# A change to a kernel

A Trainium2 kernel in raw Bass. Each change is traced through the code before it is run; then its result is given, and at the end why.

## The inputs

From the reference program:

~~~python
kernel_name = 'mk_pixart_resid_d1_seqx_r8_bc4d80'
~~~

The reference program's inputs, by name, type and shape:

~~~text
x: float32 [16, 128, 128]
ctx_1024: float32 [16, 128, 128]
cond_1024: float32 [16, 128]
L0_xcond_fusion_W: float32 [128, 256]
L0_xcond_fusion_b: float32 [128]
L0_xcond_ln_gamma: float32 [128]
L0_xcond_ln_beta: float32 [128]
L0_ffn_Wq: float32 [128, 128]
L0_ffn_bq: float32 [128]
L0_ffn_Wk: float32 [128, 128]
L0_ffn_bk: float32 [128]
L0_ffn_Wv: float32 [128, 128]
L0_ffn_bv: float32 [128]
L0_ffn_Wo: float32 [128, 128]
L0_ffn_bo: float32 [128]
L0_ffn_router_w: float32 [128, 1]
L0_ffn_router_b: float32 [1]
L0_ffn_W1: float32 [4, 128, 512]
L0_ffn_b1: float32 [4, 512]
L0_ffn_W2: float32 [4, 512, 128]
L0_ffn_b2: float32 [4, 128]
L0_ffn_ln1_g: float32 [128]
L0_ffn_ln1_b: float32 [128]
L0_ffn_ln2_g: float32 [128]
L0_ffn_ln2_b: float32 [128]
~~~

## The kernel

This version passes the check below. Parts that the changes do not touch are left out, as marked.

~~~python
from contextlib import ExitStack
import concourse.bass as bass
from concourse import mybir
F32 = mybir.dt.float32
BF16 = mybir.dt.bfloat16
F32R = mybir.dt.float32r
I32 = mybir.dt.int32
U32 = mybir.dt.uint32
ALU = mybir.AluOpType
ACT = mybir.ActivationFunctionType
AX = mybir.AxisListType
P = 128
CHUNK = 512
TPC = CHUNK // P
LAYERS = 4
NHEAD = 16
HD = P // NHEAD
NE = 4
DFF = 512
# ... lines 20 to 23 left out
RSQRT_STEPS = ((0.7038757896311395, 1.6818510386049268), (0.50000015752812, 1.5000004725843))
VW = 32
R_COND, R_GAMMA, R_BETA, R_FB, R_BQ, R_BK, R_G1, R_B1LN, R_BV, R_B1 = 0, 4, 5, 6, 7, 8, 9, 10, 11, 12
NVEC = R_B1 + NE * FC
STEPS = 8
HALVES = 2
ROW = 2 * P + 4
PHASES = ((1, 5), (2, 4), (3, 10))
PAIRS = STEPS // 2
def build(nc, x, ctx_w, cond, fusion_w, fusion_b, ln_gamma, ln_beta, wq, bq, wk, bk, wv, bv, wo, bo,
          router_w, router_b, w1, b1, w2, b2, ln1_g, ln1_b, ln2_g, ln2_b, out):
    B, S, D = x.shape
# ... lines 36 to 38 left out
    SCALE = float(HD) ** -0.5
    with ExitStack() as stack:
        def sb(name, shape, dt=F32):
            return stack.enter_context(nc.sbuf_tensor(name, shape, dt))
        def sem(name):
            return stack.enter_context(nc.semaphore(name))
        scores = stack.enter_context(nc.psum_tensor("scores", [P, 4, 512], F32))
        bank = [scores[:, i, :] for i in range(4)]
        bank += [stack.enter_context(nc.psum_tensor(f"bank{i}", [P, 512], F32)) for i in range(4, 8)]
        x_rows = sb("x_rows", [P, NT, P])
        ident = sb("ident", [P, P])
        rw_s = sb("rw_s", [P, 1])
# ... lines 51 to 57 stand in the diff
        fwT = sb("fwT", [P, 2, P])
        vec_rows = sb("vec_rows", [NVEC, P])
        vec = sb("vec", [P, NVEC])
        wq_s, wk_s, wv_s, wo_s = (sb(n, [P, P]) for n in ("wq_s", "wk_s", "wv_s", "wo_s"))
        w1_s, w2_s = sb("w1_s", [P, NE * DFF]), sb("w2_s", [P, NE * DFF])
        rb_bc = sb("rb_bc", [P, 1])
# ... lines 64 to 67 left out
        with nc.sbuf_tensor("early", [P, 4, 4 * CHUNK], F32) as early:
            pass
        second_stacks = sb("second_stacks", [P, 2, NHEAD // 4, CHUNK], F32R)
        late = sb("late", [P, 2 * 4 * CHUNK])
# ... lines 72 to 83 left out
        neg_gamma, neg_beta = sb("neg_gamma", [P, 1]), sb("neg_beta", [P, 1])
        fus = sb("fus", [P, CHUNK])
        x1 = fus[:, :].rearrange("p (t c) -> p t c", c=P)
        xn = sb("xn", [P, TPC, P])
        xnb = sb("xnb", [P, 2, TPC, P])
        xnT = sb("xnT", [P, CHUNK])
# ... lines 90 to 95 stand in the diff
        def v_block(t, hh):
            at = (t * NHEAD + hh) * VW
            return v_z[:, at:at + VW]
        def v_dims(j):
            at = j * (VW + HD)
            return v_z[:, at:at + TPC * 4 * 4 * VW].rearrange("p (n y) -> p n y", y=4 * VW)[:, :, 0:HD]
        mneg = sb("mneg", [P, 2, 4, 32], BF16)
        mnegT = sb("mnegT", [P, 2, P], BF16)
        probs = sb("probs", [P, 2, NHEAD, P])
        max_banks, exp_banks = (scores[:, at:at + 2, :].rearrange("p i (j q) -> p i j q", q=P) for at in (0, 2))
        sums = sb("sums", [P, P])
        att = sb("att", [P, CHUNK])
# ... lines 108 to 117 left out
        def phase_of(i):
            return sum(at <= i for at in first_slot[1:])
# ... lines 120 to 122 left out
        k_spread, q_spread = (nc.dram_tensor(n, [NG - 1, NHEAD // 4, P, CHUNK], F32) for n in ("key_stacks", "query_stacks"))
# ... lines 124 to 130 left out
        before = sb("before", [P, NT + 1, NE])
# ... lines 132 to 149 left out
        hid = space[:, 0:1024].rearrange("p (i c) -> p i c", i=2)
        hidT = space[:, 1024:2048].rearrange("p (i c) -> p i c", i=2)
        space = h[1]
        xs = space[:, 0:512].rearrange("p (i c) -> p i c", i=4)
        acc = space[:, 512:1024].rearrange("p (i c) -> p i c", i=4)
        acc_st = space[:, 1024:1048].rearrange("p (i c) -> p i c", i=4)
# ... lines 156 to 168 stand in the diff
        tile_in = [sem(f"tile_in{i}") for i in range(NS)]
        scattered = [s[f"scattered{g}"] for g in range(NG)]
        def col(r):
            return vec[:, r:r + 1]
        def tiles(ap):
            return ap.rearrange("p (t c) -> p t c", c=P)
        def chunk_of(k):
            c = (k % STEPS) // 2
            return slice(c * CHUNK, (c + 1) * CHUNK)
# ... lines 178 to 186 left out
        def wait(eng, name, value):
            if not isinstance(value, int) or value > 0:
                eng.wait_ge(s[name], value)
        def token_stats(dve, ch, src, slot, first=0, between=None):
            for i in range(TPC):
                last = dve.bn_stats(st[:, slot, first + i, :], src(i))
# ... lines 193 to 196 left out
        class Coefficients:
# ... lines 198 to 214 left out
            def link(self, i):
# ... lines 216 to 235 left out
                if i < 11:
                    step, j = divmod(i - 5, 3)
                    half, one_and_half = RSQRT_STEPS[step]
# ... lines 239 to 247 left out
        def normalise(dve, dst, src, slot, first=0, between=None):
# ... lines 249 to 266 left out
        def _(sp):
            xr = x.rearrange("b s d -> s b d")
            r = 0
            for v in (cond[0:LAYERS, :], ln_gamma, ln_beta, fusion_b, bq, bk, ln1_g, ln1_b, bv,
                      b1.rearrange("e (c d) -> (e c) d", d=P)):
                v2 = v if len(v.shape) == 2 else v.rearrange("(o d) -> o d", o=1)
                if r == 0:
                    sp.dma_start(x_rows[:, 0:TPC, :], xr[:, 0:TPC, :]).then_inc(x_in[0], 16)
                    sp.dma_start(ctx_rows[:, :, :], ctx_w[0:LAYERS].rearrange("l h i -> h l i")).then_inc(s["ctx_in"], 16)
                sp.dma_start(vec_rows[r:r + v2.shape[0], :], v2).then_inc(s["vec_in"], 16)
                r += v2.shape[0]
            for c in range(1, NG):
                sp.dma_start(x_rows[:, TPC * c:TPC * (c + 1), :], xr[:, TPC * c:TPC * (c + 1), :]).then_inc(x_in[c], 16)
            sp.dma_start(fw_rows[:, :, :], fusion_w.rearrange("h (a i) -> h a i", a=2)).then_inc(s["fw_in"], 16)
            for t, w in ((wq_s, wq), (wk_s, wk), (wv_s, wv), (wo_s, wo)):
                sp.dma_start(t[:, :], w).then_inc(s["attw_in"], 16)
            for t, v in ((bo_bc, bo), (g2_bc, ln2_g), (b2ln_bc, ln2_b), (rb_bc, router_b)):
                sp.dma_start(t[:, :], v.rearrange("(o d) -> o d", o=1).to_broadcast([P, v.shape[0]])).then_inc(s["bc_in"], 16)
            sp.dma_start(rw_s[:, :], router_w).then_inc(s["rw_in"], 16)
            sp.dma_start(w1_s[:, :].rearrange("d (e f) -> d e f", e=NE), w1.rearrange("e d f -> d e f")).then_inc(s["w1_in"], 16)
            for e in range(NE):
                sp.dma_start(w2_s[:, e * DFF:(e + 1) * DFF].rearrange("f (c d) -> f c d", d=P),
                             w2[e].rearrange("(c f) d -> f c d", f=P)).then_inc(s["w2_in"], 16)
            sp.wait_ge(s["blank_r"], 1)
            sp.dma_start(table.ap().rearrange("(k p) c -> p k c", p=P),
                         blank[:, :].unsqueeze(1).to_broadcast([P, ROWS // P, ROW])).then_inc(s["blanked"], 16)
            sp.wait_ge(s["prep_T"], 1)
            sp.dma_start(b2_bc, b2.rearrange("(o e) d -> o (e d)", o=1).to_broadcast([P, NE * P])).then_inc(s["b12_in"], 16)
            sp.wait_ge(s["s_ready"], LAYERS * STEPS)
            sp.dma_start(b1_bc, b1.rearrange("(o e) f -> o (e f)", o=1).to_broadcast([P, NE * DFF])).then_inc(s["b12_in"], 16)
# ... lines 297 to 303 stand in the diff
                sp.dma_start(stacks[g % 2][:, :, :].bitcast(F32), dram.ap()[g - 1].rearrange("j p c -> p j c")).then_inc(s[into], 16)
            for g in range(1, NG):
                if g == 1:
                    sp.wait_ge(s["h_ready"], LAYERS * STEPS)
                else:
                    sp.wait_ge(s["st_p"], HALVES * TPC * (g - 1))
                spread_rows(g, k_spread, k_hi, k_lo, (0, 1), (2, 3), "k_hi_r", "k_lo_r", "k_out", "k_in", k_st)
                spread_rows(g, q_spread, q_hi, q_lo, (0, 2), (1, 3), "q_hi_r", "q_lo_r", "q_out", "q_in", q_st)
            for i in range(NS):
                b = phase_of(i)
                if i == first_slot[b]:
                    sp.wait_ge(s["steer_r"], b + 1)
                    for g in range(PHASES[b - 1][0] + 1 if b else 0, PHASES[b][0] + 1):
                        sp.wait_ge(scattered[g], 16 * TPC)
                row = sp.value_load(steer[0:1, 2, i:i + 1], min_val=0, max_val=ROWS - P)
                sp.dma_start(sorted_tile(i), table.ap()[bass.ds(row, P), :]).then_inc(tile_in[i], 16)
            sp.wait_ge(s["out_done"], 16 * NS)
        @block.gpsimd
        def _(pool):
            pool.memset(ident[:, :], 0.0).then_inc(s["ident_done"], 1)
            pool.memset(ident_bf[:, :], 0.0).then_inc(s["ident_done"], 1)
            pool.wait_ge(s["ident_done"], 2)
            for m in (ident[:, :], ident_bf[:, :]):
                pool.affine_select(out=m, in_=m, compare_op=ALU.not_equal, fill=1.0, base=0,
                                   pattern=[[-1, P]], channel_multiplier=1).then_inc(s["ident_done"], 1)
            pool.memset(blank[:, :], 1.0).then_inc(s["blank_r"], 1)
            pool.memset(minus_half[:, :], -0.5)
            pool.memset(a_buf[0][:, :, :, 0:1], 0.0).then_inc(s["pool_init"], 1)
            pool.memset(a_buf[1][:, :, :, P - 1:P], 0.0).then_inc(s["pool_init"], 1)
            pool.memset(mneg[:, :, :, :], 0.0).then_inc(s["pool_init"], 1)
            pool.memset(ones_z[:, :, :], 0.0).then_inc(s["pool_init"], 1)
# ... lines 335 to 343 left out
            def layer_norm(l, j):
# ... lines 345 to 352 left out
                pool.tensor_tensor(ln_sum[:, :, :], pair_st[:, slot, :, 1:3], pair_st[:, slot, :, 4:6],
                                   ALU.add).then_inc(s["ln_p"], 1)
                after(1)
                pool.tensor_tensor(var4, diff, diff, ALU.mult).then_inc(s["ln_p"], 1)
                after(2)
                pool.tensor_scalar(v, ln_sum[:, :, 1], 4.0 / P, 4.0 * EPS, ALU.mult, ALU.add).then_inc(s["ln_p"], 1)
                after(4)
                pool.tensor_tensor(v, v, var4, ALU.add).then_inc(s["ln_p"], 1)
# ... lines 361 to 366 left out
                pool.tensor_scalar(pair_co[:, slot, 0, :], r, -2.0, 1.0, ALU.mult, ALU.mult).then_inc(s["ln_p"], 1)
                pool.tensor_tensor(pair_co[:, slot, 1, :], ln_sum[:, :, 0], r, ALU.mult).then_inc(s["ln_p"], 1)
# ... lines 369 to 380 left out
            pool.wait_ge(s["pool_init"], 4)
            for j in range(4):
                pool.memset(ones_z[:, j, j * HD:(j + 1) * HD], 1.0).then_inc(s["pool_init"], 1)
# ... lines 384 to 402 left out
            def coefficients(n, slot):
                def after(i):
                    pool.wait_ge(s["norm_p"], LINKS * n + i)
                diff, v, var4, r = (norm_tmp[:, i, :] for i in range(4))
                pool.wait_ge(s["norm_st_r"], n + 1)
                pool.tensor_tensor(diff, norm_st[:, slot, :, 1], norm_st[:, slot, :, 4], ALU.subtract).then_inc(s["norm_p"], 1)
                pool.tensor_tensor(norm_sum[:, :, :], norm_st[:, slot, :, 1:3], norm_st[:, slot, :, 4:6],
                                   ALU.add).then_inc(s["norm_p"], 1)
                after(1)
                pool.tensor_tensor(var4, diff, diff, ALU.mult).then_inc(s["norm_p"], 1)
                after(2)
                pool.tensor_scalar(v, norm_sum[:, :, 1], 4.0 / P, 4.0 * EPS, ALU.mult, ALU.add).then_inc(s["norm_p"], 1)
                after(4)
                pool.tensor_tensor(v, v, var4, ALU.add).then_inc(s["norm_p"], 1)
                after(5)
                pool.tensor_tensor(r, v, minus_half[:, 0:TPC], ALU.pow).then_inc(s["norm_p"], 1)
                after(6)
                pool.tensor_scalar(norm_co[:, slot, 0, :], r, 2.0, 1.0, ALU.mult, ALU.mult).then_inc(s["norm_p"], 1)
                pool.tensor_tensor(norm_co[:, slot, 1, :], norm_sum[:, :, 0], r, ALU.mult).then_inc(s["norm_p"], 1)
                after(8)
                pool.sem_inc(s["norm_co_r"], 1)
            def residual(g):
                pool.wait_ge(s["xn_r"], g + 1)
                wait(pool, "r1_r", g - 1)
                pool.tensor_tensor(xnb[:, g % 2, :, :], xn[:, :, :], bo_bc[:, :].unsqueeze(1).to_broadcast([P, TPC, P]),
                                   ALU.add).then_inc(s["xnb_r"], 1)
            def skip_rows(g):
                pool.wait_ge(s["x1_r"], g + 1)
                pool.tensor_tensor(pay[:, TPC * g:TPC * g + TPC, P:2 * P], x1[:, :, :],
                                   b2ln_bc[:, :].unsqueeze(1).to_broadcast([P, TPC, P]), ALU.add).then_inc(s["x1b_r"], 1)
            def running_counts(g):
                pool.wait_ge(s["mask_r"], g + 1)
                for t in range(TPC * g, TPC * g + TPC):
                    wait(pool, "cum_r", t)
                    pool.tensor_tensor(before[:, t + 1, :], before[:, t, :], mask[:, t, :], ALU.add).then_inc(s["cum_r"], 1)
            def scatter_rows(g, first=0, last=TPC):
                pool.wait_ge(s["place_r"], g + 1)
                pool.wait_ge(s["xh1_r"], g + 1)
                pool.wait_ge(s["x1b_r"], g + 1)
# ... lines 442 to 467 left out
            def spread(p):
                pool.wait_ge(s["acc_r"], min(2 * p + 2, NS))
                wait(pool, "acc_rs_r", p)
                pool.tensor_scalar(acc_var[:, :], acc_mv[:, p % 4, :, 1], EPS, 1.0, ALU.add, ALU.mult).then_inc(s["acc_p"], 1)
# ... lines 472 to 474 left out
            def put(i):
                pool.wait_ge(s["o_r"], i + 1)
                rows = sorted_tile(i)
                pool.indirect_dma_start(out.rearrange("b s d -> (b s) d"),
                                        bass.IndirectOffsetOnAxis(rows[:, 2 * P:2 * P + 1].bitcast(U32), 0),
                                        rows[:, 0:P], None, bounds_check=NT * P - 1, oob_is_err=False).then_inc(s["out_done"], 16)
# ... lines 481 to 494 left out
        def _(pe):
            def turn(dst, src, n=P):
                return pe.transpose(dst, src, ident[0:n, 0:n])
            pe.wait_ge(s["ident_done"], 4)
# ... lines 499 to 501 left out
            last.then_inc(s["prep_T"], 1)
            pe.wait_ge(s["vec_in"], 16 * 10)
            turn(bank[1][:, 0:NVEC], vec_rows[:, :], NVEC).then_inc(s["prep_T"], 1)
            def turn_x(c):
                pe.wait_ge(s["x_norm"], c + 1)
                for t in range(TPC):
                    last = turn(rows_bank(c)[:, t * P:(t + 1) * P], n_buf[:, c, t, :])
                last.then_inc(s["x_rowsT"], 1)
            def gate_in(l, k, layer0=False):
                n = l * STEPS + k
                if layer0:
                    wait(pe, "b_r", n - 2)
                    pe.wait_ge(s["x_cols"], k // 2 + 1)
# ... lines 515 to 521 left out
            def to_rows(l, k):
                n, m = l * STEPS + k, l * PAIRS + k // 2
                if l == 0 and 0 <= k < 4:
                    pe.wait_ge(s["x_cols"], k + 1)
# ... lines 526 to 528 left out
                src = h[k % 2][:, chunk_of(k)]
                for t in range(TPC):
                    dst = rows_bank(k)[:, t * P:(t + 1) * P]
# ... lines 532 to 538 left out
            def to_cols(l, k):
                n = l * STEPS + k
                wait(pe, *norm_done(l, k))
                wait(pe, "h_ready", n)
                for t in range(TPC):
                    last = turn(cols_bank[:, t * P:(t + 1) * P], n_buf[:, k % 4, t, :])
                last.then_inc(s["cols_ready"], 1)
            turn_x(0)
            pe.wait_ge(s["prep_cols"], 2)
            def window(l, j, first=0, last=PAIRS, layer0=False):
# ... lines 549 to 551 left out
                if first <= j - 3 < last:
                    to_cols(l, 2 * j - 6)
# ... lines 554 to 557 left out
                if first <= j - 3 < last:
                    to_cols(l, 2 * j - 5)
            for j in range(PAIRS):
# ... lines 561 to 563 left out
                if j == 1:
                    pe.wait_ge(s["fw_in"], 16)
                    for a in range(2):
                        last = turn(bank[6][:, a * P:(a + 1) * P], fw_rows[:, a, :])
                    last.then_inc(s["prep_T"], 1)
                    pe.wait_ge(s["prep_cols"], 3)
            for l in range(1, LAYERS):
                for j in range(PAIRS):
# ... lines 572 to 578 stand in the diff
                pe.matmul(dst[:, :], fwT[:, 1, :], h[1][:, g * CHUNK:(g + 1) * CHUNK], start=False,
# ... lines 580 to 586 stand in the diff
            def turn_xn(g, dst=bank[7]):
                pe.wait_ge(s["xn_r"], g + 1)
                for t in range(TPC):
                    last = turn(dst[:, t * P:(t + 1) * P], xn[:, t, :])
                last.then_inc(s["xnT_p"], 1)
            def keys(g, dst=bank[7]):
                pe.wait_ge(s["xnT_s"], g + 1)
                pe.matmul(dst[:, :], wk_s[:, :], xnT[:, :], start=True, stop=True).then_inc(s["k_p"], 1)
# ... lines 595 to 614 stand in the diff
                    last = pe.matmul(dst[:, t * P:(t + 1) * P], xnT[:, t * P:(t + 1) * P], wv_s[:, :],
                                     start=True, stop=True)
                last.then_inc(s["v_p"], 1)
# ... lines 618 to 631 stand in the diff
                (g, t), (g1, t1) = divmod(n, TPC), divmod(n + 1, TPC)
                pe.wait_ge(s["mT_s"], n + 1)
                wait(pe, "exp_r", HALVES * n + h)
                if more:
                    pe.wait_ge(s["mx_r"], HALVES * (n + 1) + h)
                    if t1 == 0:
                        pe.wait_ge(s["k_in"], 16 * g1)
                        pe.wait_ge(s["q_in"], 16 * g1)
                for j in range(4):
# ... lines 641 to 651 stand in the diff
                                         start=False, stop=True)
                if more:
                    top.then_inc(s["sc_p"], 1)
                last.then_inc(s["st_p"], 1)
            def turn_shift(n):
                pe.wait_ge(s["mx_r"], HALVES * (n + 1))
                pe.matmul(max_banks[:, 0, 0, :], mneg[:, n % 2, :, :].rearrange("p i c -> p (i c)"), ident_bf[:, :],
                          start=True, stop=True).then_inc(s["mT_p"], 1)
            def weighted_values(n):
                g, t = divmod(n, TPC)
                pe.wait_ge(s["exp_r"], HALVES * (n + 1))
# ... lines 663 to 665 left out
                for half in range(2):
                    for j in range(4):
                        for i in range(4):
                            hh = 4 * i + j
                            last = pe.matmul(bank[4][32 * i:32 * i + 32, half * P:(half + 1) * P],
                                             ones_z[:, j, :] if half else v_block(t, hh),
                                             probs[:, n % 2, hh, :], start=(j == 0), stop=(j == 3))
# ... lines 673 to 693 left out
            def ranks(g):
                pe.wait_ge(s["mask_r"], g + 1)
                pe.wait_ge(s["cum_r"], TPC * (g + 1))
                at = TPC * g
                pe.matmul(bank[5][:, 8:24], low_tri[:, :], mask[:, TPC * g:TPC * g + TPC, :].rearrange("p t e -> p (t e)"),
                          start=True, stop=False)
                last = pe.matmul(bank[5][:, 8:24], ones_f[:, :], before[:, at:at + TPC, :].rearrange("p t e -> p (t e)"),
                                 start=False, stop=True)
                if g in [last_group for last_group, _ in PHASES]:
                    last = pe.matmul(bank[5][:, 32:32 + NE], ones_f[:, :], before[:, at + TPC, :], start=True, stop=True)
                last.then_inc(s["rank_p"], 1)
            to_rows(LAYERS - 1, STEPS - 2)
            pe.wait_ge(s["h_ready"], (LAYERS - 1) * STEPS + 2)
            pe.wait_ge(s["b_r"], LAYERS * STEPS)
            fusion(0, bank[0])
            to_cols(LAYERS - 1, STEPS - 6)
            to_rows(LAYERS - 1, STEPS - 1)
            to_cols(LAYERS - 1, STEPS - 5)
            turn_fusion(0, bank[1])
            to_cols(LAYERS - 1, STEPS - 4)
            to_cols(LAYERS - 1, STEPS - 3)
# ... lines 715 to 733 stand in the diff
                score_step(n, 0)
                if n == 0:
                    turn_fusion(1)
                if t == 1 and g < NG - 1:
                    keys(g + 1)
                if t == 2 and 1 <= g < NG - 1:
# ... lines 740 to 749 left out
                if t == 1 and g < NG - 1:
                    queries(g + 1)
# ... lines 752 to 757 left out
                if n + 1 < NT:
                    turn_shift(n + 1)
# ... lines 760 to 772 left out
            def hidden(i):
                at = chosen[i] = pe.value_load(steer[0:1, 0, i:i + 1], min_val=0, max_val=(NE - 1) * DFF)
# ... lines 775 to 786 left out
            def output(i):
                at = chosen.pop(i)
                dst = bank[(7, 4)[i % 2]][:, 0:P]
# ... lines 790 to 795 left out
                for c in range(FC):
                    last = pe.matmul(dst, hidT[:, i % 2, c * P:(c + 1) * P], w2_s[:, bass.ds(at + c * P, P)],
# ... lines 798 to 816 left out
                if i == 2:
                    router(NG - 1)
                if i == 3:
                    ranks(NG - 1)
        @block.scalar
        def _(act):
# ... lines 823 to 830 stand in the diff
            act.activation(vec[:, :], bank[1][:, 0:NVEC], ACT.Identity)
            act.activation(neg_gamma[:, :], bank[1][:, R_GAMMA:R_GAMMA + 1], ACT.Identity, scale=-1.0)
            act.activation(neg_beta[:, :], bank[1][:, R_BETA:R_BETA + 1], ACT.Identity, scale=-1.0)
            act.activation(gate_wT[:, :, P + 1], bank[1][:, R_COND:R_COND + LAYERS], ACT.Identity, scale=-1.0)
            act.activation(gate_wT[:, :, P], bank[1][:, R_COND:R_COND + LAYERS], ACT.Identity).then_inc(s["prep_cols"], 1)
            act.wait_ge(s["prep_cols"], 2)
            def x_cols(c):
                act.wait_ge(s["x_rowsT"], c + 1)
                act.activation(xT[:, c * CHUNK:(c + 1) * CHUNK], rows_bank(c)[:, :], ACT.Identity).then_inc(s["x_cols"], 1)
            def gates(l, k, layer0=False):
# ... lines 841 to 844 left out
                src = u_bank(k, layer0)[:, :]
                w = gate_wT[:, l]
                sign = 1.0 if layer0 else -1.0
                act.activation(keep_buf[:, i, :], src, ACT.Sigmoid, bias=w[:, P + 1:P + 2],
                               scale=-sign).then_inc(s["keep_r"], dirs)
                act.activation(src, src, ACT.Tanh, bias=w[:, P:P + 1], scale=sign).then_inc(s["gated"], dirs)
            def norm(l, k):
                wait(act, "coef", l * PAIRS + k // 2 + 1)
                wait(act, "cols_ready", l * STEPS + k - 3)
                slot, at = (k // 2) % PAIRS, TPC * (k % 2)
                for i in range(TPC):
                    last = act.activation(n_buf[:, k % 4, i, :], rows_bank(k)[:, i * P:(i + 1) * P], ACT.Identity,
                                          scale=pair_co[:, slot, 0, at + i:at + i + 1],
                                          bias=pair_co[:, slot, 1, at + i:at + i + 1])
                last.then_inc(s["n_act"], 1)
            def affine(l, k):
                wait(act, "cols_ready", l * STEPS + k + 1)
                act.activation(h[k % 2][:, chunk_of(k)], cols_bank[:, :], ACT.Identity,
                               scale=neg_gamma[:, :], bias=neg_beta[:, :]).then_inc(s["h_ready"], 1)
# ... lines 864 to 875 left out
            for j in range(PAIRS):
                window(0, j, layer0=True)
                for c in ((1, 2), (3,), (), ())[j]:
                    x_cols(c)
                if j == 1:
                    act.wait_ge(s["prep_T"], 3)
                    act.activation(fwT[:, :, :], bank[6][:, 0:2 * P].rearrange("p (a h) -> p a h", a=2),
                                   ACT.Identity).then_inc(s["prep_cols"], 1)
                if j == 3:
                    whole = v_z.shape[1] // P
                    act.activation(v_z[:, 0:whole * P].rearrange("p (n c) -> p n c", c=P), zeros.to_broadcast([P, whole, P]),
                                   ACT.Identity, scale=0.0).then_inc(s["vz_z"], 1)
                    act.activation(v_z[:, whole * P:], ident[:, 0:v_z.shape[1] - whole * P], ACT.Identity,
                                   scale=0.0).then_inc(s["vz_z"], 1)
            for l in range(1, LAYERS):
                for j in range(PAIRS):
                    window(l, j, first=-PAIRS)
            def fusion(g, src=bank[6]):
                act.wait_ge(s["fus_p"], g + 1)
                wait(act, "x1b_r", g)
                wait(act, "xn_r", g)
                act.activation(fus[:, :], src[:, :], ACT.Identity, scale=-1.0, bias=col(R_FB)).then_inc(s["fus_s"], 1)
            def xn_cols(g, src=bank[7]):
                act.wait_ge(s["xnT_p"], g + 1)
                wait(act, "v_p", g)
                act.activation(xnT[:, :], src[:, :], ACT.Identity).then_inc(s["xnT_s"], 1)
            def key_cols(g, src=bank[7]):
                act.wait_ge(s["k_p"], g + 1)
                wait(act, "k_out", 16 * 4 * (g - 1))
                act.activation(k_hi[:, :], src[:, :], ACT.Identity, bias=col(R_BK)).then_inc(s["k_hi_r"], 1)
            def query_cols(g, src=bank[6]):
# ... lines 907 to 920 stand in the diff
                if g == 0:
                    act.wait_ge(s["vz_z"], 2)
                for j in range(4):
                    src = bank[6][:, :].rearrange("p (n y) -> p n y", y=4 * HD)[:, :, j * HD:(j + 1) * HD]
                    last = act.activation(v_dims(j), src, ACT.Identity)
                last.then_inc(s["v_r"], 1)
            def shift_rows(n):
                act.wait_ge(s["mT_p"], n + 1)
                act.activation(mnegT[:, n % 2, :], max_banks[:, 0, 0, :], ACT.Identity).then_inc(s["mT_s"], 1)
# ... lines 930 to 937 stand in the diff
                               bias=col(R_B1LN)).then_inc(s["xaT_s"], 1)
            norm(LAYERS - 1, STEPS - 5)
            fusion(0, bank[0])
            affine(LAYERS - 1, STEPS - 6)
            norm(LAYERS - 1, STEPS - 3)
            affine(LAYERS - 1, STEPS - 5)
            affine(LAYERS - 1, STEPS - 4)
# ... lines 945 to 958 stand in the diff
            for n in range(NT):
                g, t = divmod(n, TPC)
                exp_half(n, 0)
                if t == 1 and g < NG - 1:
                    key_cols(g + 1)
# ... lines 964 to 970 left out
                if t == 1 and g < NG - 1:
                    query_cols(g + 1)
# ... lines 973 to 978 left out
            def tile_cols(i):
                act.wait_ge(s["xsT_p"], i + 1)
                wait(act, "y_p", i - 3)
                act.activation(xs[:, i % 4, :], bank[6][:, 0:P], ACT.Identity, scale=col(R_G1),
                               bias=col(R_B1LN)).then_inc(s["xs_r"], 1)
# ... lines 984 to 995 left out
        def _(dve):
# ... lines 997 to 999 left out
            def x_stats(chunks):
                for i, c in enumerate(chunks):
# ... lines 1002 to 1004 left out
            def x_norm(chunks, links):
                ch.then(links.finish())
                for i, c in enumerate(chunks):
                    normalise(dve, lambda t: n_buf[:, c, t, :], lambda t: x_rows[:, TPC * c + t, :],
                              2, TPC * i).then_inc(s["x_norm"], 1)
            for chunks in ((0,), (1, 2)):
                x_norm(chunks, x_stats(chunks))
            dve.wait_ge(s["pool_init"], 2)
            def masks():
                dve.wait_ge(s["ident_done"], 4)
                dve.reduce_sum(row32[:, :], ident[:, :].rearrange("p (i c) -> p c i", c=32),
# ... lines 1016 to 1027 stand in the diff
                wait(dve, "gated", n + dirs)
                wait(dve, "s_ready", n)
                dve.scalar_tensor_tensor(out=b_bank[:, :], in0=keep_buf[:, i, :], scalar=1.0, in1=u_bank(k, layer0)[:, :],
                                         op0=ALU.subtract, op1=ALU.mult).then_inc(s["b_r"], dirs)
            def scan(l, k, layer0=False):
                n, d = l * STEPS + k, k % 2
# ... lines 1034 to 1040 left out
                dve.tensor_tensor_scan(out_s, a, b, 0.0, ALU.mult, ALU.add).then_inc(s["s_ready"], 1)
# ... lines 1042 to 1048 left out
            def norm(l, k):
                wait(dve, "coef", l * PAIRS + k // 2 + 1)
                if l == 0 and k == 0:
                    dve.wait_ge(s["x_rowsT"], NG)
                wait(dve, "cols_ready", l * STEPS + k - 3)
                slot, at = (k // 2) % PAIRS, TPC * (k % 2)
# ... lines 1055 to 1059 left out
            def window(l, j, first=0, last=PAIRS, scans=True, layer0=False, side=None,
                       before_norm=no_link):
                rows, normed = first <= j - 1 < last, first <= j - 2 < last
# ... lines 1063 to 1092 left out
            class Norm:
# ... lines 1094 to 1101 left out
                def finish(self, ch, dst, name):
                    ch.then(self.co.finish())
                    normalise(dve, dst, self.src, 2).then_inc(s[name], 1)
            class SharedNorm:
                def __init__(self, n, slot, src):
                    self.n, self.slot, self.src = n, slot, src
                    for i in range(TPC):
                        last = dve.bn_stats(norm_st[:, slot, i, :], src(i))
                    last.then_inc(s["norm_st_r"], 1)
                def finish(self, dst, name):
                    dve.wait_ge(s["norm_co_r"], self.n + 1)
                    for i in range(TPC):
                        last = dve.tensor_scalar(dst(i), self.src(i), norm_co[:, self.slot, 0, i:i + 1],
                                                 norm_co[:, self.slot, 1, i:i + 1], ALU.mult, ALU.subtract)
                    last.then_inc(s[name], 1)
            def front_rows(g, fused=bank[7]):
                dve.wait_ge(s["fusT_p"], g + 1)
                x_g = x_rows[:, g * TPC:(g + 1) * TPC, :]
                dve.tensor_tensor(x1[:, :, :], tiles(fused[:, :]), x_g, ALU.add).then_inc(s["x1_r"], 1)
# ... lines 1121 to 1125 left out
            def finish_front(g, norm):
                wait(dve, "xnb_r", g)
                wait(dve, "xnT_p", g)
                norm.finish(xn_tile, "xn_r")
            window(LAYERS - 1, PAIRS, scans=False)
            front_rows(0, fused=bank[1])
# ... lines 1132 to 1142 stand in the diff
                dve.wait_ge(s["sc_p"], HALVES * n + h + 1)
                if h == 0:
                    wait(dve, "mT_p", n - 1)
                dve.tensor_reduce(mneg[:, n % 2, h::2, 0:4], max_banks, AX.X, ALU.max, negate=True).then_inc(s["mx_r"], 1)
            def attended(ch, n):
                g, t = divmod(n, TPC)
# ... lines 1149 to 1152 left out
                dve.tensor_tensor(att[:, t * P:(t + 1) * P], bank[4][:, 0:P], sums[:, :],
                                  ALU.mult).then_inc(s["att_r"], 1)
            def first_norm(g, n):
                dve.wait_ge(s["wo_p"], g + 1)
                dve.wait_ge(s["xnb_r"], g + 1)
                dve.tensor_tensor(r1[:, :, :], tiles(bank[5][:, :]), xnb[:, g % 2, :, :], ALU.add).then_inc(s["r1_r"], 1)
# ... lines 1159 to 1162 left out
            def route(ch, g):
                dve.wait_ge(s["key_p"], g + 1)
                ch.then(dve.tensor_scalar(key[:, :], bank[5][:, 0:TPC], rb_bc[:, :], None, ALU.add))
# ... lines 1166 to 1179 left out
            def steering(ch, b):
                n, at = PHASES[b][1], slice(first_slot[b], first_slot[b + 1])
# ... lines 1182 to 1184 left out
                if b:
                    dve.scalar_tensor_tensor(out=jump[:, :], in0=taken[:, 1:NE], scalar=float(REGION), in1=have[:, 0:NE - 1],
                                             op0=ALU.add, op1=ALU.subtract)
                    ch.then(dve.tensor_tensor(left[:, :], have[:, :], taken[:, :], ALU.subtract))
                else:
                    dve.tensor_scalar(jump[:, :], have[:, 0:NE - 1], -1.0, float(REGION), ALU.mult, ALU.add)
                    ch.then(dve.tensor_copy(left[:, :], have[:, :]))
                for e in range(1, NE - 1):
                    ch.then(dve.tensor_tensor(left[:, e:e + 1], left[:, e:e + 1], left[:, e - 1:e], ALU.add))
                ch.then(dve.tensor_tensor(past[:, 0:n, :], per_slot[0:1, 0:n, :],
                                          left[:, 0:NE - 1].unsqueeze(1).to_broadcast([1, n, NE - 1]), ALU.is_ge))
                ch.then(dve.tensor_tensor(shift[:, 0:n, :], past[:, 0:n, :],
                                          jump[:, :].unsqueeze(1).to_broadcast([1, n, NE - 1]), ALU.mult))
                dve.tensor_reduce(expert[:, 0:n], past[:, 0:n, :], AX.X, ALU.add)
                ch.then(dve.tensor_reduce(moved[:, 0:n], shift[:, 0:n, :], AX.X, ALU.add))
                if b:
                    dve.scalar_tensor_tensor(out=steer[:, 2, at], in0=moved[:, 0:n], scalar=taken[:, 0:1], in1=row0[0:1, 0:n],
                                             op0=ALU.add, op1=ALU.add)
                else:
                    dve.tensor_tensor(steer[:, 2, at], moved[:, 0:n], row0[0:1, 0:n], ALU.add)
                dve.tensor_scalar(steer[:, 0, at], expert[:, 0:n], float(DFF), None, ALU.mult)
                dve.tensor_scalar(steer[:, 1, at], expert[:, 0:n], float(P), None, ALU.mult).then_inc(s["steer_r"], 1)
                if b + 1 == len(PHASES):
                    return
                ch.then(dve.tensor_scalar(cut[:, b, 1:NE], left[:, 0:NE - 1], float(P * n), None, ALU.min))
                if b:
                    ch.then(dve.tensor_tensor(fresh[:, :], cut[:, b, 1:NE + 1], cut[:, b, 0:NE], ALU.subtract))
                    ch.then(dve.tensor_tensor(taken[:, :], taken[:, :], fresh[:, :], ALU.add))
                else:
# ... lines 1214 to 1227 stand in the diff
                if n + 1 < NT:
                    maxima(n + 1, 0)
                if n == 0:
                    front_rows(1)
                    front, norms = SharedNorm(0, 0, x1_tile), 1
                if t == 1 and g < NG - 1:
                    low_keys(g + 1)
# ... lines 1235 to 1238 left out
                if n + 1 < NT:
                    maxima(n + 1, 1)
# ... lines 1241 to 1245 left out
                if t == 1:
                    if g < NG - 1:
                        low_queries(g + 1)
# ... lines 1249 to 1265 left out
            def biased(i):
                at = chosen[i]
                dve.wait_ge(s["hid_p"], i + 1)
                wait(dve, "hidT_p", i - 1)
                dve.tensor_tensor(hid[:, i % 2, :], bank[i % 2][:, :], b1_bc[:, bass.ds(at * FC, DFF)], ALU.add).then_inc(s["hid_r"], 1)
            def gathered(ch, i):
                at = chosen.pop(i)
# ... lines 1273 to 1276 left out
            def finished(ch, i):
                dve.wait_ge(s["acc_rs_r"], i // 2 + 1)
                rows = sorted_tile(i)
# ... lines 1280 to 1282 left out
                dve.scalar_tensor_tensor(out=rows[:, 0:P], in0=acc[:, i % 4, :], scalar=acc_rs[:, i // 2 % 4, i % 2:i % 2 + 1],
                                         in1=rows[:, P:2 * P], op0=ALU.mult, op1=ALU.add).then_inc(s["o_r"], 1)
# ... lines 1285 to 1327 left out
~~~

## The check

Each version is built for the chip and then run in the instruction-level simulator with its race detector on. The run must end, and the outputs must be finite and agree with the reference within bounds. A version can fail by a data race, a semaphore race, a deadlock, NaN or inf, wrong values, a read of memory that it has not written, or a refusal by the build. The simulator fills memory that was never written with NaN and refuses most reads of bytes that still belong to an earlier tile.

## Change 1, to the kernel above

~~~diff
--- before.py
+++ after.py
@@ -51,7 +51,7 @@
         ident_bf = sb("ident_bf", [P, P], BF16)
         row32 = sb("row32", [P, 32])
         pick = sb("pick", [P, 4, P], BF16)
-        sel = sb("sel", [P, 4, NHEAD // 4, P], F32R)
+        own = sb("own", [P, 4])
         ctx_rows = sb("ctx_rows", [P, LAYERS, P])
         gate_wT = sb("gate_wT", [P, LAYERS, P + 2])
         fw_rows = sb("fw_rows", [P, 2, P])
@@ -90,6 +90,7 @@
         q_hi, q_lo, k_hi, k_lo = (sb(n, [P, CHUNK], F32R) for n in ("q_hi", "q_lo", "k_hi", "k_lo"))
         q_st, k_st = ([sb(n, [P, NHEAD // 4, CHUNK], F32R), second_stacks[:, i, :, :]]
                       for i, n in enumerate(("q_st", "k_st")))
+        q_own, k_cols = sb("q_own", [P, 4, CHUNK]), sb("k_cols", [P, CHUNK])
         v_z = sb("v_z", [P, TPC * NHEAD * VW + 3 * (VW + HD)])
         ones_z = sb("ones_z", [P, 4, VW])
         bv_cols = sb("bv_cols", [P, P])
@@ -156,13 +157,13 @@
         acc_mv = space[:, 1048:1064].rearrange("p (k i c) -> p k i c", k=4, i=2)
         acc_var, acc_rs = space[:, 1064:1066], space[:, 1066:1074].rearrange("p (k i) -> p k i", k=4)
         names = """x_in0 x_in1 x_in2 x_in3 ctx_in vec_in fw_in rw_in attw_in bc_in b12_in w1_in w2_in out_done
-        ident_done pool_init sel_z vz_z mask_done x_norm x_rowsT x_cols prep_T prep_cols
+        ident_done pool_init vz_z mask_done x_norm x_rowsT x_cols prep_T prep_cols
         u_ready keep_r gated b_r decay s_ready rows_ready st_r ln_p coef n_dve n_act cols_ready h_ready dve1
         fus_p fus_s fusT_p x1_r xn_r xnT_p xnT_s q_p q_hi_r q_lo_r k_p k_hi_r k_lo_r v_p v_r
-        ks_p ks_act qs_p qs_act xnb_r x1b_r norm_st_r norm_p norm_co_r
+        xnb_r x1b_r norm_st_r norm_p norm_co_r
         sc_p mx_r mT_p mT_s st_p exp_r pv_p att_r bv_c bvo_p bo_r wo_p r1_r xh1_r xh1T_p xaT_s key_p mask_r
         blank_r blanked consts cum_r rank_p place_r scattered0 scattered1 scattered2 scattered3 steer_r
-        k_out k_in q_out q_in
+        k0_r q0_r k_out k_in q_out q_in
         xsT_p xs_r hid_p hid_r hidT_p relu_r y_p acc_r acc_p acc_rs_r o_r dve2""".split()
         s = {n: sem(n) for n in names}
         x_in = [s[f"x_in{i}"] for i in range(NG)]
@@ -297,7 +298,7 @@
             def spread_rows(g, dram, whole, rest, whole_at, rest_at, whole_r, rest_r, out, into, stacks):
                 spread = dram.ap()[g - 1].rearrange("j (i b d) c -> b (j i) d c", i=4, b=4)
                 for src, planes, ready in ((whole, whole_at, whole_r), (rest, rest_at, rest_r)):
-                    sp.wait_ge(s[ready], g + 1)
+                    sp.wait_ge(s[ready], g)
                     for b in planes:
                         sp.dma_start(spread[b], src[:, :].bitcast(F32)).then_inc(s[out], 16)
                 sp.wait_ge(s[out], 16 * 4 * g)
@@ -572,7 +573,7 @@
                     window(l, j, first=-PAIRS)
             def fusion(g, dst=bank[6]):
                 if g:
-                    pe.wait_ge(s["q_lo_r"], g)
+                    wait(pe, "q_lo_r", g - 1)
                     pe.wait_ge(s["h_ready"], LAYERS * STEPS)
                     pe.wait_ge(s["s_ready"], LAYERS * STEPS)
                 pe.matmul(dst[:, :], fwT[:, 0, :], h[0][:, g * CHUNK:(g + 1) * CHUNK], start=True, stop=False)
@@ -580,7 +581,7 @@
                           stop=True).then_inc(s["fus_p"], 1)
             def turn_fusion(g, dst=bank[7]):
                 pe.wait_ge(s["fus_s"], g + 1)
-                wait(pe, "k_lo_r", g)
+                wait(pe, "k_lo_r", g - 1)
                 for t in range(TPC):
                     last = turn(dst[:, t * P:(t + 1) * P], fus[:, t * P:(t + 1) * P])
                 last.then_inc(s["fusT_p"], 1)
@@ -595,20 +596,6 @@
             def queries(g, dst=bank[6]):
                 wait(pe, "v_r", g)
                 pe.matmul(dst[:, :], wq_s[:, :], xnT[:, :], start=True, stop=True).then_inc(s["q_p"], 1)
-            def stack_keys():
-                for j in range(4):
-                    if j == 0:
-                        pe.wait_ge(s["k_lo_r"], 1)
-                        pe.wait_ge(s["q_lo_r"], 1)
-                    for lo, src in enumerate((k_hi, k_lo)):
-                        last = pe.matmul(bank[j][:, :], sel[:, lo, j, :], src[:, :], start=(lo == 0), stop=(lo == 1))
-                    last.then_inc(s["ks_p"], 1)
-            def stack_queries():
-                for j in range(4):
-                    pe.wait_ge(s["ks_act"], j + 1)
-                    for lo, src in enumerate((q_hi, q_lo)):
-                        last = pe.matmul(bank[j][:, :], sel[:, 2 + lo, j, :], src[:, :], start=(lo == 0), stop=(lo == 1))
-                    last.then_inc(s["qs_p"], 1)
             def values(g, dst=bank[6]):
                 pe.wait_ge(s["fus_s"], min(g + 2, NG))
                 for t in range(TPC):
@@ -618,14 +605,19 @@
             def head_rows(h, i, t):
                 at = 32 * (2 * i + h)
                 return slice(at, at + 32), slice(t * P, (t + 1) * P)
+            def operands(g, rows, j, at):
+                if g == 0:
+                    return q_own[rows, j, at], k_cols[rows, at]
+                return q_st[g % 2][rows, j, at], k_st[g % 2][rows, j, at]
             def maxima_of(n, h):
                 g, t = divmod(n, TPC)
                 wait(pe, "mx_r", HALVES * n + h)
                 for j in range(4):
+                    pe.wait_ge(s["q0_r"], j + 1)
                     for i in range(2):
                         rows, at = head_rows(h, i, t)
-                        last = pe.matmul(max_banks[:, i, j, :], q_st[g % 2][rows, j, at], k_st[g % 2][rows, j, at],
-                                         start=True, stop=True)
+                        q, k = operands(g, rows, j, at)
+                        last = pe.matmul(max_banks[:, i, j, :], q, k, start=True, stop=True)
                 last.then_inc(s["sc_p"], 1)
             def score_step(n, h):
                 more = n + 1 < NT
@@ -641,11 +633,11 @@
                     for i in range(2):
                         if more:
                             rows, at = head_rows(h, i, t1)
-                            top = pe.matmul(max_banks[:, i, j, :], q_st[g1 % 2][rows, j, at], k_st[g1 % 2][rows, j, at],
-                                            start=True, stop=True)
+                            q, k = operands(g1, rows, j, at)
+                            top = pe.matmul(max_banks[:, i, j, :], q, k, start=True, stop=True)
                         rows, at = head_rows(1 - h, i, t)
-                        pe.matmul(exp_banks[:, i, j, :], k_st[g % 2][rows, j, at], q_st[g % 2][rows, j, at],
-                                  start=True, stop=False)
+                        q, k = operands(g, rows, j, at)
+                        pe.matmul(exp_banks[:, i, j, :], k, q, start=True, stop=False)
                     for i in range(2):
                         rows, at = head_rows(1 - h, i, t)
                         last = pe.matmul(exp_banks[:, i, j, :], pick[rows, j, :], mnegT[rows, n % 2, :],
@@ -715,19 +707,17 @@
             turn_xn(0, bank[0])
             pe.wait_ge(s["attw_in"], 64)
             keys(0, bank[1])
-            queries(0, bank[0])
-            to_cols(LAYERS - 1, STEPS - 2)
-            to_cols(LAYERS - 1, STEPS - 1)
-            pe.wait_ge(s["mask_done"], 3)
-            stack_keys()
-            stack_queries()
+            queries(0, bank[3])
             pe.wait_ge(s["bv_c"], 1)
             pe.matmul(bank[4][:, 0:P], bv_cols[:, :], wo_s[:, :], start=True, stop=True).then_inc(s["bvo_p"], 1)
-            pe.wait_ge(s["qs_act"], 4)
+            to_cols(LAYERS - 1, STEPS - 2)
+            pe.wait_ge(s["k0_r"], 1)
             maxima_of(0, 0)
+            maxima_of(0, 1)
+            to_cols(LAYERS - 1, STEPS - 1)
+            turn_shift(0)
             fusion(1)
-            maxima_of(0, 1)
-            turn_shift(0)
+            pe.wait_ge(s["mask_done"], 2)
             pe.wait_ge(s["pool_init"], 8)
             for n in range(NT):
                 g, t = divmod(n, TPC)
@@ -823,8 +813,6 @@
             act.wait_ge(s["ident_done"], 4)
             act.activation(key[:, :], ident[:, 0:TPC], ACT.Sigmoid)
             zeros = ident[:, :].unsqueeze(1)
-            act.activation(sel[:, :, :, :].rearrange("p a j c -> p (a j) c"), zeros.to_broadcast([P, NHEAD, P]),
-                           ACT.Identity, scale=0.0).then_inc(s["sel_z"], 1)
             act.wait_ge(s["prep_T"], 1)
             act.activation(gate_wT[:, :, 0:P], tiles(bank[0][:, :]), ACT.Identity).then_inc(s["prep_cols"], 1)
             act.wait_ge(s["prep_T"], 2)
@@ -907,14 +895,9 @@
                 act.wait_ge(s["q_p"], g + 1)
                 wait(act, "q_out", 16 * 4 * (g - 1))
                 act.activation(q_hi[:, :], src[:, :], ACT.Identity, bias=col(R_BQ)).then_inc(s["q_hi_r"], 1)
-            def key_stacks():
-                for j in range(4):
-                    act.wait_ge(s["ks_p"], j + 1)
-                    act.activation(k_st[0][:, j, :], bank[j][:, :], ACT.Identity).then_inc(s["ks_act"], 1)
-            def query_stacks():
-                for j in range(4):
-                    act.wait_ge(s["qs_p"], j + 1)
-                    act.activation(q_st[0][:, j, :], bank[j][:, :], ACT.Identity).then_inc(s["qs_act"], 1)
+            def own_keys():
+                act.wait_ge(s["k_p"], 1)
+                act.activation(k_cols[:, :], bank[1][:, :], ACT.Identity, bias=col(R_BK)).then_inc(s["k0_r"], 1)
             def value_rows(g):
                 act.wait_ge(s["v_p"], g + 1)
                 wait(act, "pv_p", TPC * g)
@@ -930,8 +913,13 @@
             def exp_half(n, h):
                 wait(act, "pv_p", n - 1)
                 act.wait_ge(s["st_p"], HALVES * n + h + 1)
-                act.activation(probs[:, n % 2, 1 - h::2, :].rearrange("p (j i) q -> p j i q", i=2),
-                               exp_banks.rearrange("p i j q -> p j i q"), ACT.Exp, scale=SCALE).then_inc(s["exp_r"], 1)
+                if n < TPC:
+                    dst = probs[:, n % 2, :, :].rearrange("p (i h j) q -> p h i j q", i=2, j=4)[:, 1 - h]
+                    src = exp_banks
+                else:
+                    dst = probs[:, n % 2, 1 - h::2, :].rearrange("p (j i) q -> p j i q", i=2)
+                    src = exp_banks.rearrange("p i j q -> p j i q")
+                act.activation(dst, src, ACT.Exp, scale=SCALE).then_inc(s["exp_r"], 1)
             def xa_cols(g):
                 act.wait_ge(s["xh1T_p"], g + 1)
                 act.activation(xaT[:, :], bank[5][:, :], ACT.Identity, scale=col(R_G1),
@@ -945,14 +933,11 @@
             norm(LAYERS - 1, STEPS - 2)
             norm(LAYERS - 1, STEPS - 1)
             affine(LAYERS - 1, STEPS - 3)
+            act.activation(bv_cols[:, :], ident[:, :], ACT.Identity, scale=0.0, bias=col(R_BV)).then_inc(s["bv_c"], 1)
             xn_cols(0, bank[0])
-            key_cols(0, bank[1])
-            query_cols(0, bank[0])
+            own_keys()
             affine(LAYERS - 1, STEPS - 2)
             affine(LAYERS - 1, STEPS - 1)
-            key_stacks()
-            act.activation(bv_cols[:, :], ident[:, :], ACT.Identity, scale=0.0, bias=col(R_BV)).then_inc(s["bv_c"], 1)
-            query_stacks()
             act.activation(sums[:, 0:TPC], ident[:, 0:TPC], ACT.Exp)
             fusion(1)
             shift_rows(0)
@@ -1016,12 +1001,8 @@
                                AX.X).then_inc(s["mask_done"], 1)
                 dve.wait_ge(s["mask_done"], 1)
                 dve.tensor_copy(pick[:, :, :], row32[:, 0:4].unsqueeze(2).to_broadcast([P, 4, P])).then_inc(s["mask_done"], 1)
-                dve.wait_ge(s["sel_z"], 1)
-                eye = ident[:, :].rearrange("p (h d) -> p h d", d=HD).unsqueeze(2).to_broadcast([P, NHEAD, 2, HD])
-                for i, b in enumerate((slice(0, 2), slice(2, 4), slice(0, 4, 2), slice(1, 4, 2))):
-                    blocks = sel[:, i, :, :].rearrange("p j (i b d) -> p (j i) b d", b=4, d=HD)[:, :, b, :]
-                    last = dve.tensor_scalar(blocks, eye, 1.0, None, ALU.mult)
-                last.then_inc(s["mask_done"], 1)
+                dve.tensor_reduce(own[:, :], ident[:, :].rearrange("p (i j d) -> p j i d", j=4, d=HD), AX.XY,
+                                  ALU.add).then_inc(s["mask_done"], 1)
             def inflow(l, k, layer0=False):
                 n, i = l * STEPS + k, k % 4
                 dirs = 2 if layer0 else 1
@@ -1132,11 +1113,11 @@
             front = Norm(ch, x1_tile)
             window(LAYERS - 1, PAIRS + 1, scans=False, before_norm=lambda: front.finish(ch, xn_tile, "xn_r"))
             def low_keys(g, src=bank[7]):
-                dve.wait_ge(s["k_hi_r"], g + 1)
+                dve.wait_ge(s["k_hi_r"], g)
                 dve.scalar_tensor_tensor(out=k_lo[:, :], in0=src[:, :], scalar=col(R_BK), in1=k_hi[:, :].bitcast(F32),
                                          op0=ALU.add, op1=ALU.subtract).then_inc(s["k_lo_r"], 1)
             def low_queries(g, src=bank[6]):
-                dve.wait_ge(s["q_hi_r"], g + 1)
+                dve.wait_ge(s["q_hi_r"], g)
                 dve.scalar_tensor_tensor(out=q_lo[:, :], in0=src[:, :], scalar=col(R_BQ), in1=q_hi[:, :].bitcast(F32),
                                          op0=ALU.add, op1=ALU.subtract).then_inc(s["q_lo_r"], 1)
             def maxima(n, h):
@@ -1214,14 +1195,16 @@
                     ch.then(dve.tensor_tensor(taken[:, :], cut[:, b, 1:NE + 1], cut[:, b, 0:NE], ALU.subtract))
             ch = Chain(dve, s["dve2"])
             masks()
-            low_keys(0, bank[1])
-            low_queries(0, bank[0])
+            dve.wait_ge(s["q_p"], 1)
+            dve.wait_ge(s["mask_done"], 3)
+            for j in range(4):
+                dve.tensor_scalar(q_own[:, j, :], bank[3][:, :], col(R_BQ), own[:, j:j + 1], ALU.add, ALU.mult).then_inc(s["q0_r"], 1)
             dve.wait_ge(s["pool_init"], 4)
+            for half in range(HALVES):
+                maxima(0, half)
             dve.wait_ge(s["bc_in"], 16 * 4)
             dve.wait_ge(s["bvo_p"], 1)
             dve.tensor_tensor(bo_bc[:, :], bank[4][:, 0:P], bo_bc[:, :], ALU.add).then_inc(s["bo_r"], 1)
-            for half in range(HALVES):
-                maxima(0, half)
             dve.wait_ge(s["consts"], 2 + 2 * NE + 3 + len(PHASES) + 2 * (len(PHASES) - 1))
             for n in range(NT):
                 g, t = divmod(n, TPC)
~~~

### Trace

1. The diff, in order.
 - `sel` (4·4·128 F32R, 8192 B per partition) goes; `own` [P,4] (16 B) comes.
 - `q_own` (8192 B) and `k_cols` (2048 B) are added: net growth 2064 B.
 - Semaphores `sel_z ks_p ks_act qs_p qs_act` go; `k0_r q0_r` come.
 - `spread_rows` waits `g` instead of `g + 1`.
 - PE `fusion` and `turn_fusion` wait `g - 1` instead of `g`.
 - `stack_keys` and `stack_queries` go. `operands` picks fp32 `q_own`/`k_cols` for g=0, the stacks otherwise.
 - PE prologue: queries go to bank 3, the `bv_cols` matmul (bank 4) moves before `to_cols` 6 and 7, and `maxima_of` moves up.
 - ACT: `own_keys`, a new `exp_half` layout for n<4, `bv_cols` earlier.
 - DVE: `own` reduction, `low_*` waits `g`, `q_own` products, `maxima(0, ·)` before the `bo_bc` add.

2. Does the head mapping still match? `own` reduces `"p (i j d) -> p j i d"` with j=4, d=8 over i and d, so own[p,j]=1 when (p//8)%4 == j. Channel 44 gives 44//8=5, hence j=1. A 32-row group G=2i+h with slot j then contracts only head 4G+j = 8i+4h+j, because the other rows of `q_own` are zero. `k_cols` may stay unmasked. Old stacks held head 4j+G. Exponentials in `score_step` use 1-h, and the new destination is `(i h j)` indexed `[:, 1 - h]`: head 8i+4(1-h)+j, shape [P,2,4,128], equal to `exp_banks`. For h=0, i=1, j=3 that is 15. `weighted_values` reads natural heads 4i+j, so the order is right. The shift lives at partition 32(2i+h)+j and `pick` selects p%32==j, independent of head numbering.

3. Are the groups separated at the boundary? At n=3, `operands(g1=1)` reads stacks 1 under `k_in`/`q_in` ≥16, while `operands(0)` reads the own buffers. `exp_half(3)` uses the new layout, `exp_half(4)` the old one. Each exponential belongs to g = n//4, so `n < TPC` is the same cut.

4. Operands. `q_own` is `(bank3 + bq) * own`: one PSUM tensor and two fp32 [P,1] scalars, all starting at partition 0. DVE waits `mask_done` 3; the increments are 1 (reduce_sum), 2 (copy), 3 (`own`), so `own` is written. `vec` was written by ACT before the `prep_cols` increment that PE waits on, and `q_p` carries this to DVE. Matmuls are fp32 on both sides with K=32, N=128. The following bf16 matmul accumulates in fp32 PSUM, which is legal. Each bank i sees one row group per half: 0/2, then 1/3 after `mx_r` ≥1.

5. Shifted counts. `key_cols(1)` now makes `k_hi_r`=1; SP waits g=1 and `low_keys(1)` waits 1. At g=3 all want 3 and get it. `key_cols(2)` waits `k_out` ≥64, four DMAs of 16 for g=1, so SP has finished reading `k_hi`. `fusion(2)` waits `q_lo_r` ≥1, which is `low_queries(1)`; `turn_fusion(2)` waits `k_lo_r` ≥1 likewise. For g=1 both vanish: queries(0) and keys(0) were never in banks 6 and 7, and `fusion(1)` still waits `h_ready` and `s_ready` 32.

6. Can queries in bank 3 hit an earlier user or `to_cols`? The definition of `cols_bank` is left out. The old `stack_keys` wrote banks 0 to 3 after `to_cols(7)` with no wait on `affine(7)`, so a passing version implies `cols_bank` is none of those. Row banks: ACT's `norm(5..7)` precede `xn_cols`, whose `xnT_s` PE waits on in `keys`. DVE work before `xn_r` is ordered by `turn_xn`. Bank 3 is then read by DVE and rewritten by `score_step(0,0)`, after `maxima_of` waited `q0_r` 4.

7. Bank 4 earlier: could it be `cols_bank`, so that `to_cols(6)` destroys the bv product? The definition is not printed. `fwT` is turned through bank 6 in layer 0 at j=1, before the first `to_cols` (j=3), and `fusion(g)` into bank 6 waits for all `h_ready`; both point to bank 6. ACT's `bv_c` comes after all its norms, which releases row banks. Some risk remains here, without a printed line that proves a fault.

8. Banks 0 and 1 for `maxima_of(0,0)`: bank 0 was read by `xn_cols` (`xnT_s` 1), bank 1 by `own_keys` (`k0_r` 1, waited). Both orders are explicit.

9. DVE now reads bank 4 for `bo_bc` after `maxima(0,1)`. Does `weighted_values(0)` overwrite it first? It waits `exp_r` ≥2, hence `st_p` 2, hence `score_step(0,1)`, which waits `mx_r` ≥ 2·1+1 = 3. The third increment is `maxima(1,0)`, behind the `bo_bc` add on DVE's strict FIFO. This closes the lost ordering. Pool's wait on `bo_r` is in left-out lines and names its own semaphore.

10. Deadlock walk. PE: keys, queries, bvo (`bv_c` comes before `xn_cols`, already passed), `to_cols(6)` (`h_ready` 30 from `affine(5)`, already issued before `xn_cols`), `k0_r`. DVE makes `q0_r` 1 to 4, then takes `sc_p` 1 and gives `mx_r` 1. PE does `maxima_of(0,1)`, then `to_cols(7)`, which needs `h_ready` 31: `affine(6)` follows `own_keys` and its `cols_ready` 31 is there. `turn_shift(0)` needs `mx_r` 2, given before DVE waits on anything new. `fusion(1)` needs 32 from `affine(7)`. ACT then runs `fusion(1)` and `shift_rows(0)`; PE has issued both producers. No cycle.

11. `pick` needs `mask_done` ≥2; its increments come in order from one engine. `pool_init` 4 precedes the DVE write into `mneg`. `turn_shift(0)` reads the zeroed rest of `mneg` through `mx_r`. Stacks 0 are first written by DMA for g=2 and read after `k_in` 32, so no unwritten bytes are read.

12. Space: `early` spans 32 KiB and `second_stacks` plus `late` fill 32 KiB, so the new buffers do not land on it; growth is about 2 KiB and the total cannot be formed. The riskiest new access is the later bank 4 read, closed by `pe.wait_ge(s["mx_r"], HALVES * (n + 1) + h)`. The forecast is a pass, with the unseen bank assignment as the remaining doubt.

Verdict before the run: it passes the check (chance of passing: 82 in 100).

### Result

The version passed the check. It also gave the right result on a Trainium2 chip.

## Why change 1 passed

A near version failed with a data race:

~~~text
PsumBankConflict: PSUM bank conflict (core 0): PE WRITE(scores) and the earlier DVE READ(scores) both use PSUM bank 0, partitions 0-31, and nothing orders them: the earlier instruction is DVE instruction #324 and engine PE is only synchronized with DVE instructions through #321.
[cut]
~~~

From that version to this one:

~~~diff
--- before.py
+++ after.py
@@ -708,5 +708,5 @@
             pe.wait_ge(s["attw_in"], 64)
             keys(0, bank[1])
-            queries(0, bank[0])
+            queries(0, bank[3])
             pe.wait_ge(s["bv_c"], 1)
             pe.matmul(bank[4][:, 0:P], bv_cols[:, :], wo_s[:, :], start=True, stop=True).then_inc(s["bvo_p"], 1)
@@ -1199,5 +1199,5 @@
             dve.wait_ge(s["mask_done"], 3)
             for j in range(4):
-                dve.tensor_scalar(q_own[:, j, :], bank[0][:, :], col(R_BQ), own[:, j:j + 1], ALU.add, ALU.mult).then_inc(s["q0_r"], 1)
+                dve.tensor_scalar(q_own[:, j, :], bank[3][:, :], col(R_BQ), own[:, j:j + 1], ALU.add, ALU.mult).then_inc(s["q0_r"], 1)
             dve.wait_ge(s["pool_init"], 4)
             for half in range(HALVES):
~~~

The easiest place to break is the overlap that `pe.wait_ge(s["q0_r"], j + 1)` allows. At j = 0, `maxima_of(0, 0)` waits for only the first of four DVE products, then writes `max_banks`, which is `scores` banks 0 and 1. DVE may still be reading the query source for j = 1 to 3. `queries(0, bank[3])` and the matching `bank[3][:, :]` read keep that source outside both written banks. Bank 3 belongs to `exp_banks` and is first rewritten in `score_step(0, 0)`, after `maxima_of` has waited for `q0_r` 4.

The near version kept the source in `bank[0]`. Its message names a PE write and DVE read #324 in bank 0, partitions 0-31, with PE synchronized only through #321. These are likely the j = 3 and j = 0 products: four increments, ids 321 to 324, and a first wait for value 1.

The message gives the checker's rule. The Trainium skill's PSUM page states it for the chip: TensorE and VectorE must not be in one bank and quadrant at once, whichever columns they use. The near version on a chip is not run.

The trace in hindsight. The forecast was right. Step 6 decided it: bank 3 is rewritten by `score_step(0,0)` only after `q0_r` 4. Step 8 covers the earlier ACT readers of banks 0 and 1. The trace never says that bank 0 as query source would race with the wait for `q0_r` 1, and step 12 ranks bank 4 as riskiest instead.



Recounted: 2064 B growth, head 15, `h_ready` 30 and 31, `mx_r` 3 and `k_in` 32 agree with the code.

Steps 6 and 7 inferred `cols_bank` from other lines, its definition being left out, and step 9 left Pool's `bo_r` use unseen. The pass settles the bank 4 doubt of step 7 and the space total of step 12 for this version.

To carry over. When a producer releases a consumer after each slice, but every slice is computed from one PSUM bank, check that the released writes avoid that bank until the last read is waited for. Compare whole banks and quadrants, and which instruction each semaphore value covers.
